# A change to a kernel

A Trainium2 kernel in raw Bass. Each change is traced through the code before it is run; then its result is given, and at the end why.

## The inputs

From the reference program:

~~~python
kernel_name = 'mk_decoder_postln_d2_seqx_r4_f9ab96'
~~~

The reference program's inputs, by name, type and shape:

~~~text
x: float32 [32, 256, 256]
ctx_1024: float32 [32, 256, 256]
mask_BxS2_bf1: bool [32, 256]
L0_attn_Wq: float32 [256, 1024]
L0_attn_bq: float32 [1024]
L0_attn_Wk: float32 [256, 1024]
L0_attn_bk: float32 [1024]
L0_attn_Wv: float32 [256, 1024]
L0_attn_bv: float32 [1024]
L0_attn_Wo: float32 [1024, 256]
L0_attn_bo: float32 [256]
L0_xattn_igate_w: float32 [8, 768]
L0_xattn_igate_b: float32 [8]
L0_xattn_fgate_w: float32 [8, 768]
L0_xattn_fgate_b: float32 [8]
L0_xattn_out_w: float32 [256]
L0_ffn_w_gate: float32 [1024, 256]
L0_ffn_w_up: float32 [1024, 256]
L0_ffn_w_down: float32 [256, 1024]
L1_attn_norm_w: float32 [256]
L1_attn_norm_b: float32 [256]
L1_attn_in_w: float32 [256, 1024]
L1_attn_in_b: float32 [1024]
L1_attn_conv_w: float32 [512, 4]
L1_attn_conv_b: float32 [512]
L1_attn_bc_w: float32 [512, 32]
L1_attn_bc_b: float32 [32]
L1_attn_dtr_w: float32 [512, 16]
L1_attn_dtr_b: float32 [16]
L1_attn_dt_w: float32 [16, 512]
L1_attn_dt_b: float32 [512]
L1_attn_out_w: float32 [512, 256]
L1_attn_out_b: float32 [256]
L1_xattn_Wq: float32 [256, 256]
L1_xattn_bq: float32 [256]
L1_xattn_Wkv: float32 [256, 512]
L1_xattn_bkv: float32 [512]
L1_xattn_Wp: float32 [256, 256]
L1_xattn_bp: float32 [256]
L1_ffn_weight: float32 [256, 256]
~~~

## The kernel

This version passes the check below. Parts that the changes do not touch are left out, as marked.

~~~python
from contextlib import ExitStack
import numpy as np
import concourse.bass as bass
from concourse import mybir
B, S, D = 32, 256, 256
P = 128
TB, KC = S // P, D // P
SLOTS = 2
TURNS = B // SLOTS
AH, AD = 16, 64
POOL = 4
INNER = AH * AD
IC = INNER // P
HC = AH * POOL
MH, MD = 8, 32
FI = 1024
FC = FI // P
CH, CB = 512, 4
NS = 16
TAPS = 4
# ... lines 21 to 33 stand in the diff
    ident = np.eye(P, dtype=f)
    pool = np.zeros((P, TB, POOL), f)
    pool[:, :, 0] = tok == 0
    for c in range(1, POOL):
# ... lines 38 to 54 stand in the diff
        rate = float(f(DT_MAX)) * (n + 1)
        for tokens in np.array_split(np.arange(S), int(np.ceil(rate * S / DECAY_SPAN))):
            mid, end = tokens[len(tokens) // 2], tokens[-1]
            after = np.arange(end + 1, S)
            decu[row, tokens], decc[row, tokens] = np.exp(rate * (tokens - mid)), np.exp(rate * (mid - tokens))
            rep[[n, NS + n], [0, 1], row] = 1.0
            row += 1
            if len(after):
                decu[row, tokens], decc[row, after] = np.exp(rate * (tokens - end)), np.exp(rate * (end - after))
                rep[[n, NS + n], [0, 1], row] = 1.0
                row += 1
# ... lines 66 to 73 stand in the diff
    ALU, ACT, AX = mybir.AluOpType, mybir.ActivationFunctionType, mybir.AxisListType
    MUL, ADD, SUB, MAX, MIN = ALU.mult, ALU.add, ALU.subtract, ALU.max, ALU.min
    V, T, G, A = nc.vector, nc.tensor, nc.gpsimd, nc.scalar
# ... lines 77 to 80 left out
    with ctx:
        ctx.enter_context(nc.allow_non_contiguous_dma(reason="small vectors of the prologue"))
        def sb(name, shape, dt=f32):
            return ctx.enter_context(nc.sbuf_tensor(name, shape, dt))
        def sem(name):
            return ctx.enter_context(nc.semaphore(name))
        PS = ctx.enter_context(nc.psum_tensor("PS", [P, 8, 512], f32))
# ... lines 88 to 96 stand in the diff
        mhalf = sb("mhalf", [P, 16])
        ones8 = sb("ones8", [MH, S])
# ... lines 99 to 116 left out
        bcdW = sb("bcdW", [P, CB, 64])
        bcdb = sb("bcdb", [64, 1])
        dtW = sb("dtW", [64, CH])
        dtb = sb("dtb", [P, CB])
# ... lines 121 to 130 stand in the diff
        w_loaded = sem("w_loaded")
        x_loaded = [sem(f"x_loaded{k}") for k in range(2)]
        raw_loaded = sem("raw_loaded")
        tiles_set = sem("tiles_set")
        pooled = sem("pooled")
        wq_turned = sem("wq_turned")
        wq_kept = sem("wq_kept")
        sum_kept = sem("sum_kept")
        kv_made = sem("kv_made")
        kv_kept = sem("kv_kept")
        keys_made = sem("keys_made")
        keys_kept = sem("keys_kept")
        kbias_made = sem("kbias_made")
        kbias_kept = sem("kbias_kept")
        vals_made = sem("vals_made")
        vals_kept = sem("vals_kept")
        folded_stored = sem("folded_stored")
        gates_turned = sem("gates_turned")
        sign_made = sem("sign_made")
        sign_turned = sem("sign_turned")
# ... lines 151 to 158 left out
        with ExitStack() as early:
            def tmp(name, shape, dt=f32):
                return early.enter_context(nc.sbuf_tensor(name, shape, dt))
# ... lines 162 to 179 left out
            valsT = tmp("valsT", [P, AH, D])
            gw = tmp("gw", [64, 3 * D])
            wraw = tmp("wraw", [P, FC * D])
            wtb = tmp("wtb", [P, FC * D], bf16)
# ... lines 184 to 196 stand in the diff
                G.memset(chmean[:], 1.0 / CH)
                G.memset(mhalf[:], -0.5).then_inc(tiles_set, 1)
# ... lines 199 to 203 left out
            def _(sp):
                sp.wait_ge(tiles_set, 1)
                def load(dst, src):
                    loads[0] += 1
                    sp.dma_start(dst, src).then_inc(w_loaded, 16)
# ... lines 209 to 214 left out
                for t, n in ((Wk, "L0_attn_Wk"), (Wq, "L0_attn_Wq"), (Wva, "L0_attn_Wv"), (Wo, "L0_attn_Wo"),
                             (inW, "L1_attn_in_w"), (cw, "L1_attn_conv_w"), (moW, "L1_attn_out_w"),
                             (Wp, "L1_xattn_Wp"), (sgr, "L1_ffn_weight")):
                    load(t[:], a[n].rearrange("(k p) n -> p k n", p=P))
                for t, n in ((bqT, "L0_attn_bq"), (bkT, "L0_attn_bk"), (bvT, "L0_attn_bv"), (inb, "L1_attn_in_b"),
# ... lines 220 to 232 stand in the diff
                load(bv_b[:], row("L1_xattn_bkv", D))
                load(gw[0:MH, :], a["L0_xattn_igate_w"])
                load(gw[32:32 + MH, :], a["L0_xattn_fgate_w"])
                load(igb[:], col("L0_xattn_igate_b"))
                load(fgb[32:32 + MH, :], col("L0_xattn_fgate_b"))
                load(nwb[:, 0, :], a["L1_attn_norm_w"].rearrange("(k p) -> p k", p=P))
                load(nwb[:, 1, :], a["L1_attn_norm_b"].rearrange("(k p) -> p k", p=P))
                load(bcdW[:, :, 0:32], a["L1_attn_bc_w"].rearrange("(k p) n -> p k n", p=P))
                load(bcdW[:, :, 32:48], a["L1_attn_dtr_w"].rearrange("(k p) n -> p k n", p=P))
# ... lines 242 to 255 stand in the diff
                        sp.wait_ge(tern_made, n)
                    sp.dma_start(wraw[:].rearrange("p (k n) -> p k n", n=wide),
                                 a["L0_ffn_" + name].rearrange("(k p) n -> p k n", p=P)).then_inc(raw_loaded, 16)
                sp.wait_ge(keys_kept, 8)
                sp.dma_start(keys_d.rearrange("b p n -> p b n"),
                             keysS[:].rearrange("p b k h c -> p b (k h c)")).then_inc(folded_stored, 16)
                sp.wait_ge(kbias_kept, 4)
                sp.dma_start(kbias_d.rearrange("(a b) n -> a b n", a=1),
                             kbS.rearrange("p b h c -> p b (h c)")).then_inc(folded_stored, 16)
                sp.wait_ge(vals_kept, 8)
# ... lines 266 to 268 left out
                sp.wait_ge(folded_stored, 16 * (2 + B))
            @block.tensor
            def _(pe):
# ... lines 272 to 300 left out
                for r in range(IC):
                    if r >= 2:
                        pe.wait_ge(keys_kept, r - 1)
                    for u in range(2):
                        rows = slice(AD * u, AD * (u + 1))
# ... lines 306 to 339 left out
                for n in range(3):
# ... lines 341 to 344 left out
                    for half in range(2):
# ... lines 346 to 348 left out
                        for q in range(FC):
                            if n < 2:
                                src = wtb[:, q * D + half * P:q * D + (half + 1) * P]
                            else:
                                src = wtb[:, half * FI + q * P:half * FI + (q + 1) * P]
# ... lines 354 to 356 left out
            def _(act):
# ... lines 358 to 362 left out
                for m in range(4):
                    act.wait_ge(kv_made, m + 1)
                    dst, bias = ((kT, bkT), (vT, bvT))[m // 2]
                    for u in range(4):
                        j = 4 * (m % 2) + u
                        last = A.activation(dst[:, j, :], PS[:, 1 + m, u * P:(u + 1) * P], ACT.Identity,
                                            bias=bias[:, j:j + 1])
# ... lines 370 to 386 left out
                for r in range(IC):
                    act.wait_ge(vals_made, r + 1)
                    at = 1 + 2 * (r % 2)
                    A.activation(valsT[:, 2 * r:2 * r + 2, :], PS[:, at:at + 2, 0:D], ACT.Copy).then_inc(vals_kept, 1)
                for n in range(3):
                    for half in range(2):
                        act.wait_ge(tern_turned, 2 * n + half + 1)
                        at = 2048 * (1 + half)
                        src = banks16[:, at:at + FI]
# ... lines 396 to 402 left out
            def _(dve):
                count = [0]
                def link(ins):
                    count[0] += 1
                    ins.then_inc(pro_dve, 1)
                    dve.wait_ge(pro_dve, count[0])
                dve.wait_ge(tiles_set, 1)
                dve.wait_ge(w_loaded, 16 * loads[0])
                dve.wait_ge(pooled, NX)
                V.tensor_copy(sumT[:], PS[:, 0, 0:KC * P].rearrange("p (k n) -> p k n", k=KC)).then_inc(sum_kept, 1)
# ... lines 413 to 420 stand in the diff
                gps = PS[:, 5, 0:3 * KC * 64].rearrange("p (s k n) -> p s k n", s=3, k=KC)
                V.tensor_copy(gxT[:], gps[:, 0])
                link(V.tensor_copy(gcT[:], gps[:, 1]))
                V.tensor_tensor(gcT[:], gcT[:], gps[:, 2], ADD)
# ... lines 425 to 427 left out
                for n in range(3):
# ... lines 429 to 438 left out
                    V.tensor_tensor(wtb[:], wt1, wraw[:], SUB).then_inc(tern_made, 1)
                    dve.wait_ge(tern_made, n + 1)
        def pair(name, shape, dt=f32):
            return [sb(f"{name}{s}", shape, dt) for s in range(SLOTS)]
# ... lines 443 to 449 stand in the diff
        xT = pair("xT", [P, KC, S])
        cT = pair("cT", [P, KC, S])
        X = pair("X", [P, TB, D])
        XB = pair("XB", [P, TB, D])
# ... lines 454 to 459 left out
        def carve(s, at, *dims):
            n = int(np.prod(dims))
            flat = arena[s][:, at:at + n]
            if len(dims) == 1:
                return flat
            names = " ".join("abcd"[:len(dims)])
            return flat.rearrange(f"p ({names}) -> p {names}", **dict(zip("abcd", dims)))
# ... lines 467 to 475 left out
        GT = [carve(s, 1792, 2, TB, MH) for s in range(SLOTS)]
# ... lines 477 to 503 left out
        XTK = [carve(s, 7440, TB, CH) for s in range(SLOTS)]
        UC = [carve(s, 8464, 2, S) for s in range(SLOTS)]
# ... lines 506 to 519 stand in the diff
            return [sem(n) for n in names]
        x_in = [sem(f"x_in{s}") for s in range(SLOTS)]
        c_in = [sem(f"c_in{s}") for s in range(SLOTS)]
        y_out = [sem(f"y_out{s}") for s in range(SLOTS)]
        (x_turned, x_kept, c_turned, c_kept, sc_made, sc_less_max, sc_exp, att_made, att_turned, att_kept,
         att_out, att_res) = sems("x_turned", "x_kept", "c_turned", "c_kept", "sc_made", "sc_less_max", "sc_exp",
                                  "att_made", "att_turned", "att_kept", "att_out", "att_res")
        ln_var, ln_rstd = sems("ln_var", "ln_rstd")
        x_added = sem("x_added")
        (va_made, x1_ready, x1_turned, x1_kept, gates_made, fx_made, logsig, gm_made, gm_turned, em_made, rm_cast,
         decay_made, decay_masked, qk_made, cc_made, pv_made, hv_made, hr_made, ml_res) = sems(
# ... lines 531 to 533 left out
        (q_made, q_turned, q_kept, gu_made, th_made, gu_used, p2_scaled, p2_shifted, r_made, r_turned, r_kept,
         ff_out, ff_res) = sems("q_made", "q_turned", "q_kept", "gu_made", "th_made", "gu_used", "p2_scaled",
                                "p2_shifted", "r_made", "r_turned", "r_kept", "ff_out", "ff_res")
        (n_made, n_turned, n_kept, xb_made, xp_kept, z_made, z_half, z_tanh, xc_made, xc_tanh, xa_made, bcd_made,
         bcd_kept, dt_raw, dt_low, dt_soft, dt_made, dtm_made, u_made, bc_cast, ab_made, yc_made, y_summed, g_made,
         mo_made, mo_res) = sems(
# ... lines 540 to 553 stand in the diff
        (rep_made, uc_made, ss_made, ss_kept, ss_masked, xa_turned, xa_kept, yf_made) = sems(
            "rep_made", "uc_made", "ss_made", "ss_kept", "ss_masked", "xa_turned", "xa_kept", "yf_made")
        x3_ready = sem("x3_ready")
        dve_chain, act_chain, pool_chain = sem("dve_chain"), sem("act_chain"), sem("pool_chain")
        Y = pair("Y", [P, TB, D])
        PAIR = range(SLOTS)
        def once(eng, what, i, s):
            eng.wait_ge(what, i * SLOTS + (s + 1))
        def nth(eng, what, i, per_turn, n):
            eng.wait_ge(what, i * per_turn + n)
        def settled(eng):
            eng.sem_inc(passed, 1)
# ... lines 566 to 576 left out
        XLOADS, CLOADS = 4 * 16, 2 * 16
        @block.sync
        def _(sp):
            def load_x(s, b):
                sp.dma_start(xin[s][:], x_seq[b]).then_inc(x_in[s], 16)
                sp.dma_start(keys[s][:], keys_d[b].rearrange("p (k n) -> p k n", k=KC)).then_inc(x_in[s], 16)
                sp.dma_start(kbias[s][:], kbias_d[b].rearrange("(a n) -> a n", a=1)).then_inc(x_in[s], 16)
                sp.dma_start(vals[s][:], vals_d[b].rearrange("h c n -> (h c) n")).then_inc(x_in[s], 16)
            def load_c(s, b):
                sp.dma_start(cin[s][:], c_seq[b]).then_inc(c_in[s], 16)
                sp.dma_start(mrow[s][:], a["mask"][b].rearrange("(a n) -> a n", a=1)).then_inc(c_in[s], 16)
            def store(s, b, i):
                once(sp, y_ready, i, s)
                settled(sp)
                sp.dma_start(y_seq[b], Y[s][:]).then_inc(y_out[s], 16)
            for s in PAIR:
                sp.sem_inc(y_out[s], 16)
                load_x(s, s)
                load_c(s, s)
            with sp.Fori(0, TURNS - 1) as i:
                for s in PAIR:
                    once(sp, att_out, i, s)
                    settled(sp)
                    nth(sp, x_added, i, 3 * SLOTS, s + 1)
                    settled(sp)
                    load_x(s, i * SLOTS + (SLOTS + s))
# ... lines 603 to 609 stand in the diff
                    store(s, i * SLOTS + s, i)
            for s in PAIR:
                store(s, B - SLOTS + s, TURNS - 1)
            for s in PAIR:
                sp.wait_ge(y_out[s], 16 * (TURNS + 1))
        @block.gpsimd
        def _(g):
            with g.Fori(0, TURNS) as i:
                def pow_half(s, k):
                    nth(g, ln_var, i, LNS * SLOTS, SLOTS * k + s + 1)
                    G.tensor_tensor(rstd[s][:], rstd[s][:], mhalf[:, 0:TB], ALU.pow).then_inc(ln_rstd, 1)
                def add_bias(s, src, bias):
                    for tb in range(TB):
                        last = G.tensor_tensor(XB[s][:, tb, :], src[s][:, tb, :], bias[:], ADD)
                    last.then_inc(x_added, 1)
# ... lines 625 to 627 left out
                for s in PAIR:
                    g.wait_ge(c_in[s], i * CLOADS + CLOADS)
# ... lines 630 to 671 left out
                    pow_half(s, 4)
# ... lines 673 to 678 stand in the diff
                    pow_half(s, 6)
        @block.scalar
        def _(act):
            K_ACT = 2 * SLOTS
            with act.Fori(0, TURNS) as i:
                count = [0]
                def link(ins):
                    count[0] += 1
                    ins.then_inc(act_chain, 1)
                    act.wait_ge(act_chain, i * K_ACT + count[0])
                def keep(dst, ps, made, kept, s, n=1):
                    once(act, made, i, s)
                    A.activation(dst, ps, ACT.Copy).then_inc(kept, 1)
# ... lines 692 to 714 left out
                for s in PAIR:
                    once(act, em_made, i, s)
                    for r in range(4):
                        nth(act, rm_cast, i, 4 * SLOTS, 4 * s + r + 1)
                        for u in range(2):
# ... lines 720 to 722 left out
                            last = A.activation(DC[s][:, h, S:S + P], ps[:, P:S], ACT.Exp, scale=-1.0,
                                                bias=GT[s][:, 0, 1, h:h + 1])
# ... lines 725 to 733 left out
                for s in PAIR:
                    once(act, p2_scaled, i, s)
                    for tb in range(TB):
                        last = A.activation(P2[s][:, tb, :], P2[s][:, tb, :], ACT.Copy, bias=MAGIC,
                                            scale=small[s][:, 5, tb:tb + 1])
# ... lines 739 to 745 left out
                for s in PAIR:
                    once(act, n_turned, i, s)
                    for kc in range(KC):
                        last = A.activation(xT[s][:, kc, :], bank(s, 0)[:, kc * S:(kc + 1) * S], ACT.Identity,
                                            scale=nwb[:, 0, kc:kc + 1], bias=nwb[:, 1, kc:kc + 1])
                    last.then_inc(n_kept, 1)
                for s in PAIR:
                    once(act, xb_made, i, s)
                    once(act, pads_set, i, s)
                    for c in range(CB):
                        last = A.activation(XP[s][:, c, TAPS - 1:], bank(s, 2, 2)[:, c * S:(c + 1) * S], ACT.Identity,
                                            bias=inb[:, c:c + 1])
# ... lines 758 to 768 left out
                for s in PAIR:
# ... lines 770 to 772 left out
                    A.activation(DT[s], DT[s], ACT.Ln, bias=1.0).then_inc(dt_soft, 1)
                with act.If(branch(act, i)):
                    for s in PAIR:
                        once(act, xa_turned, i, s)
                        A.activation(XTK[s].rearrange("p t n -> p (t n)"), bank(s, 0, 2), ACT.Copy).then_inc(xa_kept, 1)
                    for s in PAIR:
                        once(act, ss_made, i, s)
                        A.activation(SS[s], bank(s, 3)[:, 0:384], ACT.Copy).then_inc(ss_kept, 1)
                    skipped(act, (ab_made, NS * SLOTS))
                with act.Else():
                    for s in PAIR:
                        once(act, dt_made, i, s)
                        for n in range(NS):
                            if n >= 2:
                                nth(act, yc_made, i, NS * SLOTS, NS * s + n - 1)
                            A.activation(AB[s][n % 2][:, :, 1:], DT[s][:, :, 1:], ACT.Exp,
                                         scale=-float(n + 1)).then_inc(ab_made, 1)
                    skipped(act, (xa_kept, SLOTS), (ss_kept, SLOTS))
# ... lines 791 to 815 stand in the diff
                    keep(xT[s][:], turned(s), x5_turned, x5_kept, s)
                assert count[0] == K_ACT, count[0]
        @block.tensor
        def _(pe):
            with pe.Fori(0, TURNS) as i:
# ... lines 821 to 826 left out
                def product(dst, lhs, rhs, n):
                    for k in range(n):
                        last = T.matmul(dst, lhs(k), rhs(k), start=(k == 0), stop=(k == n - 1))
                    return last
                def toks(tb):
                    return slice(tb * P, (tb + 1) * P)
# ... lines 833 to 837 left out
                for s in PAIR:
                    once(pe, x_kept, i, s)
                    for tb in range(TB):
                        dst = bank(s, 1)[:, tb * HC:(tb + 1) * HC]
# ... lines 842 to 860 left out
                for s in PAIR:
                    once(pe, x1_kept, i, s)
                    once(pe, c_kept, i, s)
                    dst = bank(s, 1)[0:64, 0:S]
# ... lines 865 to 965 left out
                with pe.If(branch(pe, i)):
# ... lines 967 to 981 left out
                    for s in PAIR:
                        once(pe, ss_masked, i, s)
                        once(pe, xa_kept, i, s)
                        for c in range(CB):
                            dst = bank(s, 2, 2)[:, c * S:(c + 1) * S]
# ... lines 987 to 991 left out
                with pe.Else():
# ... lines 993 to 995 left out
                    for s in PAIR:
                        once(pe, u_made, i, s)
                        def cast(n):
                            dst = bank(s, 2 + n % 2)
# ... lines 1000 to 1013 left out
                for s in PAIR:
# ... lines 1015 to 1018 left out
                    last.then_inc(mo_made, 1)
                for s in PAIR:
                    once(pe, x4_ready, i, s)
# ... lines 1022 to 1088 stand in the diff
                for s in PAIR:
                    once(pe, ao_kept, i, s)
# ... lines 1091 to 1097 stand in the diff
                for s in PAIR:
                    once(pe, x5_kept, i, s)
                    for tb in range(TB):
                        last = product(bank(s, 3)[:, tb * D:(tb + 1) * D], lambda k: xT[s][:, k, toks(tb)],
                                       lambda k: sgT[:, k, :], KC)
# ... lines 1103 to 1108 stand in the diff
                    count[0] += 1
                    ins.then_inc(dve_chain, 1)
                    dve.wait_ge(dve_chain, i * K_DVE + count[0])
                def ln_stats(s, src):
# ... lines 1113 to 1119 left out
                    V.tensor_scalar(rstd[s][:], mv[s][:, :, 1], EPS, None, ADD).then_inc(ln_var, 1)
# ... lines 1121 to 1326 left out
                for s in PAIR:
                    once(dve, mo_made, i, s)
                    nth(dve, x_added, i, 3 * SLOTS, SLOTS + s + 1)
# ... lines 1330 to 1339 stand in the diff
                        last = V.tensor_tensor(VX[s][:, sb_, :, 0:XD],
# ... lines 1341 to 1357 stand in the diff
                    link(V.reciprocal(OR[s], ps[:, :, :, XD]))
                    for tb in range(TB):
                        last = V.tensor_tensor(AO[s][:, tb], ps[:, tb, :, 0:XD],
# ... lines 1361 to 1367 stand in the diff
                    ln_apply(s, R[s], X[s], 5, x5_ready)
                for s in PAIR:
                    once(dve, y_made, i, s)
                    residual(s, bank(s, 3), X, 6)
# ... lines 1372 to 1392 left out
~~~

## The check

Each version is built for the chip and then run in the instruction-level simulator with its race detector on. The run must end, and the outputs must be finite and agree with the reference within bounds. A version can fail by a data race, a semaphore race, a deadlock, NaN or inf, wrong values, a read of memory that it has not written, or a refusal by the build. The simulator fills memory that was never written with NaN and refuses most reads of bytes that still belong to an earlier tile. The race detector takes semaphore waits and drains, with what follows from them, as order. Queue order serves between TensorE's matmuls and transposes, except in the row-tile case below; on another engine it does not order a compute instruction's write after an earlier compute instruction's read, whatever the distance. It also counts as data races, when nothing orders them, two engines on one PSUM bank and 32-partition quadrant, reads included; two matmuls from different row tiles of one tiling mode into one bank and quadrant; and two Pool instructions in which different Q7 cores both read or both write the same 16 partitions, the cores being counted from each operand's start partition. A wait on an engine's compute instruction covers its earlier compute instructions. Most reads of SBUF or PSUM bytes last written under another tensor's name are refused, padding included.

## Change 1, to the kernel above

~~~diff
--- before.py
+++ after.py
@@ -21,13 +21,15 @@
 DT_MIN, DT_MAX = 0.001, 0.1
 DECAY_SPAN = 68.0
 XH, XD = 16, 16
-QB = 4
+QPIECES, KPIECES = (0, 0, 1, 0, 2, 1), (0, 1, 0, 2, 0, 1)
+SK = len(QPIECES) * XD + 1
+HB = P // XD
 EPS = 1e-5
 MAGIC = 1.5 * 2.0 ** 23
-NEG = -1e30
+NEG = -2.0 ** 100
 LNS = 7
 ARENA = 11536
-K_DVE = 193
+K_DVE = 207
 def constants():
     f = np.float32
     tok = np.arange(S).reshape(TB, P).T
@@ -38,17 +40,10 @@
         pool[:, :, c] = ((tok > 64 * (c - 1)) & (tok <= 64 * c)) / 64.0
     seen = 64 * np.arange(POOL)[None, None, None, :] <= tok[:, :, None, None]
     amask = np.where(np.broadcast_to(seen, (P, TB, AH, POOL)), 0.0, NEG).astype(f)
-    sel = np.zeros((32, 32, P), f)
-    sel[np.arange(32), np.arange(32), :] = 1.0
-    maxrow = np.zeros((XH, QB, P), f)
-    for h in range(XH):
-        maxrow[h, h // 4, 32 * (h % 4) + 16] = 1.0
-    ones17 = np.zeros((1, P), f)
-    ones17[0, 17::32] = 1.0
-    krow = np.zeros((P, 1), f)
-    krow[16::32] = 1.0
-    qrow = np.zeros((P, 1), f)
-    qrow[17::32] = 1.0
+    maxput = np.zeros((P, XH), f)
+    maxput[np.arange(3 * XH), np.arange(3 * XH) % XH] = 1.0
+    maskrow = np.zeros((P, 1), f)
+    maskrow[SK - 1] = 1.0
     decu, decc, rep = np.zeros((P, S)), np.zeros((P, S)), np.zeros((2 * NS, 2, P))
     row = 0
     for n in range(NS):
@@ -66,8 +61,7 @@
     assert row <= P
     decu *= float(f(DT_MAX))
     return {"c_ident": ident, "c_pool": pool.reshape(P, -1), "c_amask": amask.reshape(P, -1),
-            "c_sel": sel.reshape(32, -1), "c_maxrow": maxrow.reshape(XH, -1), "c_ones17": ones17,
-            "c_krow": krow, "c_qrow": qrow, "c_dec": np.hstack([decu, decc]).astype(f),
+            "c_maxput": maxput, "c_maskrow": maskrow, "c_dec": np.hstack([decu, decc]).astype(f),
             "c_rep": rep.reshape(2 * NS, 2 * P).astype(f)}
 def build(nc, a, out):
     f32, bf16 = mybir.dt.float32, mybir.dt.bfloat16
@@ -88,9 +82,9 @@
         ident = sb("ident", [P, P])
         identb = sb("identb", [P, P], bf16)
         amask = sb("amask", [P, TB * HC])
-        sel = sb("sel", [32, 32, P])
-        maxrow = sb("maxrow", [XH, QB, P])
-        ones17 = sb("ones17", [1, P])
+        place = sb("place", [P, 2, 3, HB, SK + 1], bf16)
+        maxput = sb("maxput", [P, XH], bf16)
+        maskrow = sb("maskrow", [P, 1])
         onesrow = sb("onesrow", [1, P])
         onesm = sb("onesm", [P, P])
         chmean = sb("chmean", [P, NS])
@@ -121,10 +115,8 @@
         dec = sb("dec", [P, 2 * S])
         rep = sb("rep", [2 * NS, 2 * P])
         moW = sb("moW", [P, CB, D])
-        wq4 = sb("wq4", [P, KC, QB, P])
-        wk4 = sb("wk4", [P, KC, QB, P])
-        qb4 = sb("qb4", [P, QB])
-        kb4 = sb("kb4", [P, QB])
+        Wqk = sb("Wqk", [P, 2, KC, D])
+        qkb = sb("qkb", [P, 2, KC])
         Wv = sb("Wv", [P, KC, D])
         Wp = sb("Wp", [P, KC, D])
         sgT = sb("sgT", [P, KC, D])
@@ -184,13 +176,12 @@
             sgr = tmp("sgr", [P, 2, D])
             sg1 = tmp("sg1", [P, 2, D])
             wsum = tmp("wsum", [P, 4])
-            krow = tmp("krow", [P, 1])
-            qrow = tmp("qrow", [P, 1])
+            maxput32 = tmp("maxput32", [P, XH])
             block = early.enter_context(nc.Block())
             loads = [0]
             @block.gpsimd
             def _(g):
-                for t in (bcdW, wq4, wk4, qb4, kb4, gw, bcdb):
+                for t in (bcdW, place, gw, bcdb):
                     G.memset(t[:], 0.0)
                 for t in (onesm, onesrow, ones8):
                     G.memset(t[:], 1.0)
@@ -220,13 +211,10 @@
                              (cb, "L1_attn_conv_b"), (dtb, "L1_attn_dt_b")):
                     load(t[:], a[n].rearrange("(k p) -> p k", p=P))
                 load(amask[:], a["c_amask"])
-                load(sel[:], a["c_sel"].rearrange("p (n m) -> p n m", n=32))
-                load(maxrow[:], a["c_maxrow"].rearrange("p (n m) -> p n m", n=QB))
-                load(ones17[:], a["c_ones17"])
-                load(krow[:], a["c_krow"])
+                load(maxput32[:], a["c_maxput"])
+                load(maskrow[:], a["c_maskrow"])
                 load(dec[:], a["c_dec"])
                 load(rep[:], a["c_rep"])
-                load(qrow[:], a["c_qrow"])
                 for t, n in ((bo_b, "L0_attn_bo"), (ob_b, "L1_attn_out_b"), (bp_b, "L1_xattn_bp"),
                              (hw_b, "L0_xattn_out_w")):
                     load(t[:], row(n))
@@ -242,14 +230,10 @@
                 load(bcdb[0:32, :], col("L1_attn_bc_b"))
                 load(bcdb[32:48, :], col("L1_attn_dtr_b"))
                 load(dtW[32:48, :], a["L1_attn_dt_w"])
-                for kc in range(KC):
-                    rows = slice(kc * P, (kc + 1) * P)
-                    for t, n in ((wq4, "L1_xattn_Wq"), (wk4, "L1_xattn_Wkv")):
-                        load(t[:, kc].rearrange("p b (j r) -> p (b j) r", r=32)[:, :, 0:XD],
-                             a[n][rows, 0:D].rearrange("p (h d) -> p h d", d=XD))
-                for j in range(4):
-                    for t, n in ((qb4, "L1_xattn_bq"), (kb4, "L1_xattn_bkv")):
-                        load(t[32 * j:32 * j + XD, :], a[n][0:D].rearrange("(b j d) -> j d b", b=QB, j=4)[j])
+                for t, n in enumerate(("L1_xattn_Wq", "L1_xattn_Wkv")):
+                    load(Wqk[:, t], a[n][:, 0:D].rearrange("(k p) n -> p k n", p=P))
+                for t, n in enumerate(("L1_xattn_bq", "L1_xattn_bkv")):
+                    load(qkb[:, t], a[n][0:D].rearrange("(k p) -> p k", p=P))
                 load(Wv[:], a["L1_xattn_Wkv"][:, D:2 * D].rearrange("(k p) n -> p k n", p=P))
                 for n, (name, wide) in enumerate((("w_gate", D), ("w_up", D), ("w_down", FI))):
                     if n:
@@ -413,8 +397,11 @@
                 V.tensor_copy(identb[:], ident[:])
                 link(V.tensor_scalar(sg1[:], sgr[:], 0.0, -1.0, ALU.is_lt, MUL))
                 V.scalar_tensor_tensor(sg1[:], sgr[:], 0.0, sg1[:], ALU.is_gt, ADD).then_inc(sign_made, 1)
-                V.tensor_tensor(kb4[:], kb4[:], krow[:].broadcast_to([P, QB]), ADD)
-                V.tensor_tensor(qb4[:], qb4[:], qrow[:].broadcast_to([P, QB]), ADD)
+                V.tensor_copy(maxput[:], maxput32[:])
+                for t, pieces in enumerate((QPIECES, KPIECES)):
+                    for n, part in enumerate(pieces):
+                        V.tensor_copy(place[:, t, part, :, XD * n:XD * (n + 1)],
+                                      ident[:].rearrange("p (h d) -> p h d", d=XD))
                 V.tensor_scalar(cw[:], cw[:], 0.5, None, MUL)
                 V.tensor_scalar(cb[:], cb[:], 0.5, None, MUL)
                 dve.wait_ge(gates_turned, 1)
@@ -443,7 +430,7 @@
         xin = pair("xin", [P, TB, D])
         cin = pair("cin", [P, TB, D])
         mrow = pair("mrow", [1, S], mybir.dt.uint8)
-        mneg = pair("mneg", [1, S])
+        MX3 = pair("MX3", [P, TB, P], bf16)
         keys = pair("keys", [P, KC, HC])
         kbias = pair("kbias", [1, HC])
         vals = pair("vals", [HC, D])
@@ -506,14 +493,22 @@
         SS = [carve(s, 8976, 384) for s in range(SLOTS)]
         DMIN = carve(0, 9488, 2)
         DROW = carve(0, 9490, 2)
-        Q4 = [carve(s, 0, QB, S) for s in range(SLOTS)]
-        K4 = [carve(s, 1024, QB, S) for s in range(SLOTS)]
-        VX = [carve(s, 2048, TB, XH, XD + 1) for s in range(SLOTS)]
-        MX = [carve(s, 2592, TB, XH) for s in range(SLOTS)]
-        MT = [carve(s, 2624, S) for s in range(SLOTS)]
-        PT = [[carve(s, 2880 + 512 * k, TB, S) for k in range(2)] for s in range(SLOTS)]
-        OR = [carve(s, 3904, TB, XH) for s in range(SLOTS)]
-        AO = [carve(s, 3936, TB, XH, XD) for s in range(SLOTS)]
+        def half(s, at, n):
+            return carve(s, at, n // 2).bitcast(bf16)
+        QK = [carve(s, 0, 2, KC * S) for s in range(SLOTS)]
+        QKH = [half(s, 1024, 2 * KC * S).rearrange("p (o n) -> p o n", o=2) for s in range(SLOTS)]
+        QKR = [carve(s, 1536, 2, KC * S) for s in range(SLOTS)]
+        QKM = [half(s, 2560, 2 * KC * S).rearrange("p (o n) -> p o n", o=2) for s in range(SLOTS)]
+        QKL = [half(s, 3072, 2 * KC * S).rearrange("p (o n) -> p o n", o=2) for s in range(SLOTS)]
+        STK = [[half(s, 3584 + 2048 * o, XH * S).rearrange("p (h n) -> p h n", h=XH) for o in range(2)]
+               for s in range(SLOTS)]
+        VX = [carve(s, 7680, TB, XH, XD + 1) for s in range(SLOTS)]
+        MX = [carve(s, 8224, TB, XH) for s in range(SLOTS)]
+        MXR = [carve(s, 8256, TB, XH) for s in range(SLOTS)]
+        MT3 = [half(s, 8288, S) for s in range(SLOTS)]
+        PT = [[carve(s, 8416 + 512 * k, TB, S) for k in range(2)] for s in range(SLOTS)]
+        OR = [carve(s, 9440, TB, XH) for s in range(SLOTS)]
+        AO = [carve(s, 9472, TB, XH, XD) for s in range(SLOTS)]
         def bank(s, k, n=1):
             return PS[:, 4 * s + k, :] if n == 1 else PS[:, 4 * s + k:4 * s + k + n, :].rearrange("p b n -> p (b n)")
         def sems(*names):
@@ -540,14 +535,15 @@
             "n_made", "n_turned", "n_kept", "xb_made", "xp_kept", "z_made", "z_half", "z_tanh", "xc_made", "xc_tanh",
             "xa_made", "bcd_made", "bcd_kept", "dt_raw", "dt_low", "dt_soft", "dt_made", "dtm_made", "u_made",
             "bc_cast", "ab_made", "yc_made", "y_summed", "g_made", "mo_made", "mo_res")
-        (x4_ready, x4_turned, x4_kept, q4_made, k4_made, q4_kept, k4_kept, v_made, vx_made, mneg_made, s_made,
-         mx_made, mx_turned, mt_kept, mt_placed, q4_full, st_made, pt_made, xo_made, ao_made, ao_turned, ao_kept,
-         xp_made, xp_res) = sems(
-            "x4_ready", "x4_turned", "x4_kept", "q4_made", "k4_made", "q4_kept", "k4_kept", "v_made", "vx_made",
-            "mneg_made", "s_made", "mx_made", "mx_turned", "mt_kept", "mt_placed", "q4_full", "st_made", "pt_made",
-            "xo_made", "ao_made", "ao_turned", "ao_kept", "xproj_made", "xproj_res")
+        (x4_ready, x4_turned, x4_kept, qk_proj, qk_high, qk_split, v_made, vx_made, mask_placed, placed, stacked,
+         s_made, mx_made, mx3_made, mx_turned, mt_kept, st_made, pt_made, xo_made, ao_made, ao_turned, ao_kept,
+         xproj_made) = sems(
+            "x4_ready", "x4_turned", "x4_kept", "qk_proj", "qk_high", "qk_split", "v_made", "vx_made",
+            "mask_placed", "placed", "stacked", "s_made", "mx_made", "mx3_made", "mx_turned", "mt_kept", "st_made",
+            "pt_made", "xo_made", "ao_made", "ao_turned", "ao_kept", "xproj_made")
         x5_ready, x5_turned, x5_kept, y_made, y_ready = sems("x5_ready", "x5_turned", "x5_kept", "y_made", "y_ready")
         pads_set = sem("pads_set")
+        mx3_clear = sem("mx3_clear")
         passed = sem("passed")
         at_clip = sb("at_clip", [1, 1], mybir.dt.int32)
         least_made, least_turned, flag_made = sems("least_made", "least_turned", "flag_made")
@@ -603,7 +599,7 @@
                 for s in PAIR:
                     once(sp, c_turned, i, s)
                     once(sp, va_made, i, s)
-                    once(sp, mneg_made, i, s)
+                    once(sp, mask_placed, i, s)
                     settled(sp)
                     load_c(s, i * SLOTS + (SLOTS + s))
                 for s in PAIR:
@@ -673,6 +669,16 @@
                 for s in PAIR:
                     once(g, x4_ready, i, s)
                     add_bias(s, X, bp_b)
+                for s in PAIR:
+                    g.wait_ge(c_in[s], i * CLOADS + CLOADS)
+                    once(g, mo_made, i, s)
+                    nth(g, x_added, i, 3 * SLOTS, 3 * SLOTS)
+                    if s:
+                        once(g, mask_placed, i, s - 1)
+                    settled(g)
+                    G.tensor_scalar(STK[s][1][SK - 1:SK], mrow[s][:].unsqueeze(1).broadcast_to([1, XH, S]),
+                                    -NEG, NEG, MUL, ADD).then_inc(mask_placed, 1)
+                once(g, mask_placed, i, SLOTS - 1)
                 for s in PAIR:
                     pow_half(s, 5)
                 for s in PAIR:
@@ -791,25 +797,36 @@
                 for s in PAIR:
                     keep(xT[s][:], turned(s), x4_turned, x4_kept, s)
                 for s in PAIR:
-                    once(act, q4_made, i, s)
-                    for q in range(QB):
-                        last = A.activation(Q4[s][:, q, :], bank(s, 2, 2)[:, q * S:(q + 1) * S], ACT.Identity,
-                                            bias=qb4[:, q:q + 1])
-                    last.then_inc(q4_kept, 1)
-                    once(act, k4_made, i, s)
-                    for q in range(QB):
-                        last = A.activation(K4[s][:, q, :], bank(s, 0, 2)[:, q * S:(q + 1) * S], ACT.Identity,
-                                            bias=kb4[:, q:q + 1])
-                    last.then_inc(k4_kept, 1)
-                for s in PAIR:
-                    keep(MT[s][0:XH], bank(s, 0)[0:XH, 0:S], mx_turned, mt_kept, s)
-                for s in PAIR:
+                    for o in range(2):
+                        nth(act, qk_proj, i, 2 * SLOTS, 2 * s + o + 1)
+                        for dst in (QK, QKH):
+                            for b in range(KC):
+                                last = A.activation(dst[s][:, o, b * S:(b + 1) * S], bank(s, o)[:, b * S:(b + 1) * S],
+                                                    ACT.Identity, bias=qkb[:, o, b:b + 1])
+                        last.then_inc(qk_high, 1)
+                def stack(s, r):
+                    o, pair_ = divmod(r, XH // 2)
+                    nth(act, placed, i, XH * SLOTS, XH * s + r + 1)
+                    rows = SK - o
+                    dst = STK[s][o][0:rows, 2 * pair_:2 * pair_ + 2, :].rearrange("p h n -> p (h n)")
+                    if o == 0:
+                        A.activation(dst, bank(s, r % 4)[0:rows], ACT.Identity, bias=maskrow[0:rows]).then_inc(stacked, 1)
+                    else:
+                        A.activation(dst, bank(s, r % 4)[0:rows], ACT.Copy).then_inc(stacked, 1)
+                def weights(s, h):
+                    nth(act, st_made, i, XH * SLOTS, XH * s + h + 1)
+                    if h >= 2:
+                        nth(act, xo_made, i, XH * SLOTS, XH * s + h - 1)
+                    A.activation(PT[s][h % 2], bank(s, h % 2).rearrange("p (t n) -> p t n", t=TB), ACT.Exp,
+                                 scale=XD ** -0.5).then_inc(pt_made, 1)
+                for s in PAIR:
+                    for r in range(XH):
+                        stack(s, r)
+                for s in PAIR:
+                    once(act, mx_turned, i, s)
+                    A.activation(MT3[s], bank(s, 0).bitcast(bf16)[:, 0:S], ACT.Copy).then_inc(mt_kept, 1)
                     for h in range(XH):
-                        nth(act, st_made, i, XH * SLOTS, XH * s + h + 1)
-                        if h >= 2:
-                            nth(act, xo_made, i, XH * SLOTS, XH * s + h - 1)
-                        A.activation(PT[s][h % 2], bank(s, h % 2).rearrange("p (t n) -> p t n", t=TB), ACT.Exp,
-                                     scale=XD ** -0.5).then_inc(pt_made, 1)
+                        weights(s, h)
                 for s in PAIR:
                     keep(xT[s][:], turned(s), ao_turned, ao_kept, s)
                 for s in PAIR:
@@ -1022,67 +1039,81 @@
                     turn(s, X[s], x4_turned)
                 for s in PAIR:
                     once(pe, x4_kept, i, s)
-                    for q in range(QB):
-                        last = product(bank(s, 2, 2)[:, q * S:(q + 1) * S], lambda k: wq4[:, k, q, :],
-                                       lambda k: xT[s][:, k, :], KC)
-                    last.then_inc(q4_made, 1)
-                    once(pe, mneg_made, i, s)
-                    for q in range(QB):
-                        dst = bank(s, 0, 2)[:, q * S:(q + 1) * S]
-                        for kc in range(KC):
-                            T.matmul(dst, wk4[:, kc, q, :], cT[s][:, kc, :], start=(kc == 0), stop=False)
-                        last = T.matmul(dst, ones17[:], mneg[s][:], start=False, stop=True)
-                    last.then_inc(k4_made, 1)
-                for s in PAIR:
-                    once(pe, q4_kept, i, s)
+                    for o, src in enumerate((xT, cT)):
+                        for b in range(KC):
+                            last = product(bank(s, o)[:, b * S:(b + 1) * S], lambda k: Wqk[:, o, k, b * P:(b + 1) * P],
+                                           lambda k: src[s][:, k, :], KC)
+                        last.then_inc(qk_proj, 1)
+                for s in PAIR:
                     for sb_ in range(TB):
                         last = product(bank(s, 2)[:, sb_ * D:(sb_ + 1) * D], lambda k: cT[s][:, k, toks(sb_)],
                                        lambda k: Wv[:, k, :], KC)
                     last.then_inc(v_made, 1)
-                for s in PAIR:
-                    once(pe, k4_kept, i, s)
-                    once(pe, vx_made, i, s)
-                    for r in range(TB * QB):
-                        tb, j = divmod(r, QB)
-                        if r >= 2:
-                            nth(pe, mx_made, i, TB * QB * SLOTS, TB * QB * s + r - 1)
-                        rows = slice(32 * j, 32 * j + 32)
-                        for q in range(QB):
-                            last = T.matmul(bank(s, 2 * (r % 2), 2)[:, q * S:(q + 1) * S], Q4[s][rows, q, toks(tb)],
-                                            K4[s][rows, q, :], start=True, stop=True)
-                        last.then_inc(s_made, 1)
-                for s in PAIR:
-                    nth(pe, mx_made, i, TB * QB * SLOTS, TB * QB * (s + 1))
-                    settled(pe)
-                    for tb in range(TB):
-                        last = T.transpose(bank(s, 0)[0:XH, toks(tb)], MX[s][:, tb, :], ident[:])
+                def stacks(s, r):
+                    o, pair_ = divmod(r, XH // 2)
+                    if r % (XH // 2) == 0:
+                        nth(pe, qk_split, i, 2 * SLOTS, 2 * s + o + 1)
+                    if r == 1:
+                        nth(pe, qk_high, i, 2 * SLOTS, 2 * s + 2)
+                    if r == 2:
+                        once(pe, vx_made, i, s)
+                    if r >= 4:
+                        nth(pe, stacked, i, XH * SLOTS, XH * s + r - 3)
+                    for u in range(2):
+                        b, j = divmod(2 * pair_ + u, HB)
+                        for part, src in enumerate((QKH, QKM, QKL)):
+                            last = T.matmul(bank(s, r % 4)[0:SK, u * S:(u + 1) * S], place[:, o, part, j, 0:SK],
+                                            src[s][:, o, b * S:(b + 1) * S], start=(part == 0), stop=(part == 2))
+                    last.then_inc(placed, 1)
+                def scores_of(s, h):
+                    if h == 0:
+                        nth(pe, stacked, i, XH * SLOTS, XH * (s + 1))
+                        once(pe, mask_placed, i, s)
+                    if h >= 4:
+                        nth(pe, mx_made, i, XH * SLOTS, XH * s + h - 3)
+                    for tb in range(TB):
+                        last = T.matmul(bank(s, h % 4)[:, tb * S:(tb + 1) * S], STK[s][0][0:SK, h, toks(tb)],
+                                        STK[s][1][0:SK, h, :], start=True, stop=True)
+                    last.then_inc(s_made, 1)
+                def turn_maxima(s):
+                    once(pe, mx3_made, i, s)
+                    for tb in range(TB):
+                        last = T.transpose(bank(s, 0).bitcast(bf16)[:, toks(tb)], MX3[s][:, tb, :], identb[:])
                     last.then_inc(mx_turned, 1)
-                for s in PAIR:
-                    once(pe, mt_kept, i, s)
-                    for q in range(QB):
-                        last = T.matmul(bank(s, 2, 2)[:, q * S:(q + 1) * S], maxrow[:, q, :], MT[s][0:XH],
-                                        start=True, stop=True)
-                    last.then_inc(mt_placed, 1)
-                for s in PAIR:
-                    once(pe, q4_full, i, s)
-                    def shifted(h):
-                        rows = slice(32 * (h % 4), 32 * (h % 4) + 32)
-                        if h >= 2:
-                            nth(pe, pt_made, i, XH * SLOTS, XH * s + h - 1)
-                        for sb_ in range(TB):
-                            last = T.matmul(bank(s, h % 2)[:, sb_ * S:(sb_ + 1) * S], K4[s][rows, h // 4, toks(sb_)],
-                                            Q4[s][rows, h // 4, :], start=True, stop=True)
-                        last.then_inc(st_made, 1)
-                    shifted(0)
-                    shifted(1)
-                    for h in range(XH):
-                        nth(pe, pt_made, i, XH * SLOTS, XH * s + h + 1)
-                        for tb in range(TB):
-                            last = product(bank(s, 2 + tb)[:, h * (XD + 1):(h + 1) * (XD + 1)],
-                                           lambda k: PT[s][h % 2][:, k, toks(tb)], lambda k: VX[s][:, k, h, :], TB)
-                        last.then_inc(xo_made, 1)
-                        if h + 2 < XH:
-                            shifted(h + 2)
+                def shifted(s, h):
+                    if h == 0:
+                        once(pe, mt_kept, i, s)
+                    if h >= 2:
+                        nth(pe, pt_made, i, XH * SLOTS, XH * s + h - 1)
+                    for sb_ in range(TB):
+                        dst = bank(s, h % 2)[:, sb_ * S:(sb_ + 1) * S]
+                        T.matmul(dst, STK[s][1][0:SK, h, toks(sb_)], STK[s][0][0:SK, h, :], start=True, stop=False)
+                        last = T.matmul(dst, maxput[:, h:h + 1].broadcast_to([P, P]), MT3[s], start=False, stop=True)
+                    last.then_inc(st_made, 1)
+                def weighted(s, h):
+                    nth(pe, pt_made, i, XH * SLOTS, XH * s + h + 1)
+                    for tb in range(TB):
+                        last = product(bank(s, 2 + tb)[:, h * (XD + 1):(h + 1) * (XD + 1)],
+                                       lambda k: PT[s][h % 2][:, k, toks(tb)], lambda k: VX[s][:, k, h, :], TB)
+                    last.then_inc(xo_made, 1)
+                for r in range(XH):
+                    stacks(0, r)
+                for r in range(XH):
+                    stacks(1, r)
+                    scores_of(0, r)
+                turn_maxima(0)
+                for h in range(XH):
+                    scores_of(1, h)
+                    shifted(0, h)
+                    if h:
+                        weighted(0, h - 1)
+                weighted(0, XH - 1)
+                turn_maxima(1)
+                for h in range(XH):
+                    shifted(1, h)
+                    if h:
+                        weighted(1, h - 1)
+                weighted(1, XH - 1)
                 for s in PAIR:
                     once(pe, ao_made, i, s)
                     turn(s, AO[s].rearrange("p t h d -> p t (h d)"), ao_turned)
@@ -1091,7 +1122,7 @@
                     for tb in range(TB):
                         last = product(bank(s, 1)[:, tb * D:(tb + 1) * D], lambda k: xT[s][:, k, toks(tb)],
                                        lambda k: Wp[:, k, :], KC)
-                    last.then_inc(xp_made, 1)
+                    last.then_inc(xproj_made, 1)
                 for s in PAIR:
                     once(pe, x5_ready, i, s)
                     turn(s, X[s], x5_turned)
@@ -1103,6 +1134,9 @@
                     last.then_inc(y_made, 1)
         @block.vector
         def _(dve):
+            for s in PAIR:
+                V.memset(MX3[s][:], 0.0).then_inc(mx3_clear, 1)
+            dve.wait_ge(mx3_clear, SLOTS)
             with dve.Fori(0, TURNS) as i:
                 count = [0]
                 def link(ins):
@@ -1330,10 +1364,13 @@
                     residual(s, bank(s, 2), XB, 4)
                 for s in PAIR:
                     ln_apply(s, R[s], X[s], 4, x4_ready)
-                for s in PAIR:
-                    dve.wait_ge(c_in[s], i * CLOADS + CLOADS)
-                    V.tensor_scalar(mneg[s][:], mrow[s][:], -NEG, NEG, MUL, ADD).then_inc(mneg_made, 1)
-                for s in PAIR:
+                def split(s, o):
+                    nth(dve, qk_high, i, 2 * SLOTS, 2 * s + o + 1)
+                    link(V.tensor_tensor(QKR[s][:, o], QK[s][:, o], QKH[s][:, o], SUB))
+                    link(V.tensor_copy(QKM[s][:, o], QKR[s][:, o]))
+                    V.tensor_tensor(QKL[s][:, o], QKR[s][:, o], QKM[s][:, o], SUB).then_inc(qk_split, 1)
+                for s in PAIR:
+                    split(s, 0)
                     once(dve, v_made, i, s)
                     V.memset(VX[s][:, :, :, XD:XD + 1], 1.0)
                     for sb_ in range(TB):
@@ -1341,17 +1378,17 @@
                                                bank(s, 2)[:, sb_ * D:(sb_ + 1) * D].rearrange("p (h d) -> p h d", d=XD),
                                                bv_b[:].rearrange("p (h d) -> p h d", d=XD), ADD)
                     last.then_inc(vx_made, 1)
-                for s in PAIR:
-                    for r in range(TB * QB):
-                        tb, j = divmod(r, QB)
-                        nth(dve, s_made, i, TB * QB * SLOTS, TB * QB * s + r + 1)
-                        V.tensor_reduce(MX[s][:, tb].rearrange("p (q j) -> p j q", j=4)[:, j],
-                                        bank(s, 2 * (r % 2), 2).rearrange("p (q n) -> p q n", q=QB), axis=AX.X, op=MAX,
-                                        negate=True).then_inc(mx_made, 1)
-                for s in PAIR:
-                    once(dve, mt_placed, i, s)
-                    V.tensor_tensor(Q4[s].rearrange("p q n -> p (q n)"), bank(s, 2, 2),
-                                    Q4[s].rearrange("p q n -> p (q n)"), ADD).then_inc(q4_full, 1)
+                    split(s, 1)
+                for s in PAIR:
+                    for h in range(XH):
+                        nth(dve, s_made, i, XH * SLOTS, XH * s + h + 1)
+                        V.tensor_reduce(MX[s][:, :, h], bank(s, h % 4).rearrange("p (t n) -> p t n", t=TB), axis=AX.X,
+                                        op=MAX, negate=True).then_inc(mx_made, 1)
+                    nth(dve, mx_made, i, XH * SLOTS, XH * (s + 1))
+                    link(V.tensor_copy(MX3[s][:, :, 0:XH], MX[s]))
+                    link(V.tensor_tensor(MXR[s], MX[s], MX3[s][:, :, 0:XH], SUB))
+                    link(V.tensor_copy(MX3[s][:, :, XH:2 * XH], MXR[s]))
+                    V.tensor_tensor(MX3[s][:, :, 2 * XH:3 * XH], MXR[s], MX3[s][:, :, XH:2 * XH], SUB).then_inc(mx3_made, 1)
                 for s in PAIR:
                     nth(dve, xo_made, i, XH * SLOTS, XH * (s + 1))
                     ps = PS[:, 4 * s + 2:4 * s + 4, 0:XH * (XD + 1)].rearrange("p t (h d) -> p t h d", h=XH)
@@ -1361,7 +1398,7 @@
                                                OR[s][:, tb].unsqueeze(2).broadcast_to([P, XH, XD]), MUL)
                     last.then_inc(ao_made, 1)
                 for s in PAIR:
-                    once(dve, xp_made, i, s)
+                    once(dve, xproj_made, i, s)
                     nth(dve, x_added, i, 3 * SLOTS, 2 * SLOTS + s + 1)
                     residual(s, bank(s, 1), XB, 5)
                 for s in PAIR:
~~~

### Trace

1. Hunks in order.
- Constants: `SK` = 6·16+1 = 97, `HB` = 8, `NEG` = -2^100, `K_DVE` 193 to 207.
- `sel`, `maxrow`, `ones17`, `krow`, `qrow` go. `place`, `maxput`, `maskrow`, `Wqk`, `qkb` come.
- Prologue: loads, memset and copies for those names.
- `mneg` goes, `MX3` comes, and the arena has a new layout.
- Semaphores: `qk_proj`, `qk_high`, `qk_split`, `mask_placed`, `placed`, `stacked`, `mx3_made`, `mx3_clear`.
- Sync waits `mask_placed`. Pool writes the mask row.
- ACT: projections, stacks, `MT3`, weights. PE: stacks, scores, maxima, shifted, weighted. DVE: `split`, maxima in three parts.

2. Space. The removed names free sel 16384, maxrow 2048, ones17 512, wq4 and wk4 8192, mneg 2048 bytes and small ones. The added ones take place 2·3·8·98·2 = 9408, Wqk 4096, MX3 1024 and small ones. The total shrinks.
Arena words: QK 0-1024, QKH to 1536, QKR to 2560, QKM to 3072, QKL to 3584, STK to 5632 and 7680, VX (544) to 8224, MX to 8256, MXR to 8288, MT3 (128) to 8416, PT to 9440, OR to 9472, AO to 9984. `ARENA` is 11536, and no two views overlap.

3. Counts. `split` has 2 links over 4 calls, 8; the maxima have 3 links over 2 slots, 6. 193+14 = 207. ACT gains no link. The semaphore tuple has 23 names on each side.

4. Are removed names still used? `xp_made` is renamed at its printed users. `sel` has no user in the removed or printed lines. Some PE lines such as 1000 to 1013 are left out, so its absence there cannot be read from the page.

5. Values of the stack. `place[p,t,part,j,16n+d]` is 1 where p = 16j+d and piece n is `part`. For head 9, `divmod(9, 8)` gives b=1, j=1: rows 144 to 159 of the projection, which is head 9. The six row groups multiply as hh, hm, mh, hl, lh, mm, so the sum keeps near fp32 accuracy. `place` is memset on Pool before `tiles_set`, and DVE waits `tiles_set` and `w_loaded` before copying. Column 96 stays zero, so Q row 96 is 0 plus `maskrow` = 1. K row 96 comes from Pool: 1·2^100-2^100 = 0, or -2^100, exact in bf16. No NaN source is left in 97 rows.

6. Maxima. `MX` is [P,2,16], negated. `MX3` holds three bf16 pieces in columns 0-47 and the memset zeros beyond. The memsets are waited on by `mx3_clear` ≥ 2 before the loop. Each transpose gives piece rows by token, and `MT3` takes all 128 partitions. `maxput[:, h]` is 1 at h, 16+h, 32+h, so each key partition gets minus the maximum of its query. A fully masked row gives -2^100+2^100 = 0, finite. The bf16 transpose writes 128 columns at unit step, even, starting on a word: legal by the Trainium skill's PSUM page. Both shifted matmuls on one half bank run start=True then start=False, and the other half starts only after the first is complete, so its bit clearing harms nothing.

7. PSUM reuse in one slot. Projections use banks 0 and 1, V bank 2. Stack r=0 (bank 0) waits `qk_split` 2s+1, which follows `qk_high` 2s+1. r=1 waits `qk_high` 2s+2. r=2 waits `vx_made`. r=3 uses bank 3, whose earlier users lie before `x4_kept`, itself behind DVE's `x4_ready`. r=4 waits `stacked` 16s+1, and r=15 waits 16s+12, the stack of r=11 in that bank. Scores h=0 wait all 16 stacks; h=4 waits `mx_made` 16s+1. `turn_maxima` waits `mx3_made`, behind all reductions. `shifted` h=0 waits `mt_kept`; h=1 uses bank 1, already reduced; h=2 waits `pt_made` 16s+1. `weighted` uses banks 2 and 3, clear since `mx3_made`. Ordered throughout.

8. Can it lock? ACT does all projections, then stacks of slot 0, then slot 1, then `MT3` and weights. PE runs stacks(0), then stacks(1,r) with scores(0,r). At r=4 PE needs `mx_made` 1. DVE reaches it after `split(1,1)`, which needs only `qk_high` 4 and V, all issued before the stacks. Then `turn_maxima(0)` needs DVE's slot 0 maxima only. At h=2 `shifted(0,2)` needs `pt_made` 1. ACT's weights(0,2) needs `xo_made` 1, from `weighted(0,0)`, issued at h=1. scores(1,4) needs `mx_made` 17, with DVE free to reduce slot 1. At the end `weighted(0,15)` waits `pt_made` 16, then `turn_maxima(1)` waits `mx3_made` 2, and ACT reaches `mx_turned` of slot 1 after weights(0,15). No cycle.

9. The Pool write. Output starts at partition 96, input at 0, so core 0 writes partitions that core 6 writes in `add_bias`. The Trainium skill's GPSIMD page warns that consecutive Pool instructions are no barrier between cores. The code waits `x_added` at 6i+6, whose last increment follows both `add_bias` calls and everything before. Slot 1 also waits slot 0's mask, and `once(g, mask_placed, i, SLOTS - 1)` stands before `pow_half(s, 5)`. On reads, core 0 reads partition 0, as always. SBUF only, start 96 is quadrant-aligned.

10. Does that write hit live arena bytes? Words 5632-7680 belong earlier to the mixer. `x_added` 6 comes after `x4_ready` of both slots, and `mo_made` is waited on too, so PE's last arena reads are done. ACT writes rows 0:96 of the same view, disjoint from row 96.

11. `mrow` reload: sync waits `mask_placed` for that slot, so the read is over. Pool's `c_in` wait at 32(i+1) precedes that reload, so later increments cannot meet it early.

12. Same-engine hazards on DVE. QKR, QKM, MX3 and MXR are each linked before their reader; `MX` is waited via `mx_made` 16(s+1). The next turn's writes over QKL, STK, PT or MX3 come after `y_made`, behind all PE reads. Pool ends the turn with `pow_half(s, 6)`, after `ln_var` behind `y_made`. ACT starts with data from PE, itself behind `x5_ready`. The wider arena overlap is covered.

13. Weighing. No fault on the printed lines. The riskiest new access is Pool's cross-core mask row, closed by `nth(g, x_added, i, 3 * SLOTS, 3 * SLOTS)` and the following `mask_placed` wait. Residual doubt lies in unseen users of `sel` and of the arena. The forecast is a pass.

Verdict before the run: it passes the check (chance of passing: 77 in 100).

### Result

The version passed the check.

## Why change 1 passed

A near version failed with a data race:

~~~text
RaceCondition: Serialization hazard (Pool instruction with Q7 core 6 writing SBUF partitions 96-111 then Pool instruction with Q7 core 0 writing SBUF partitions 96-111): the earlier instruction is Pool instruction #64 and engine Pool is only synchronized with Pool instructions through #60 when the current instruction issues; two Q7 cores both reading, or both writing, the same 16 SBUF partitions at the same time can corrupt data and hang the Pool engine (seen on trn2 hardware). Make the Pool engine wait for the earlier instruction's completion before it issues the current one.
Earlier instruction:
[cut]
~~~

From that version to this one:

~~~diff
--- before.py
+++ after.py
@@ -673,7 +673,11 @@
                     g.wait_ge(c_in[s], i * CLOADS + CLOADS)
                     once(g, mo_made, i, s)
+                    nth(g, x_added, i, 3 * SLOTS, 3 * SLOTS)
+                    if s:
+                        once(g, mask_placed, i, s - 1)
                     settled(g)
                     G.tensor_scalar(STK[s][1][SK - 1:SK], mrow[s][:].unsqueeze(1).broadcast_to([1, XH, S]),
                                     -NEG, NEG, MUL, ADD).then_inc(mask_placed, 1)
+                once(g, mask_placed, i, SLOTS - 1)
                 for s in PAIR:
                     pow_half(s, 5)
~~~

The riskiest access is Pool's write of `STK[s][1][SK - 1:SK]`: SK = 97, so the operand starts at partition 96. By the settled rule on Pool operands, Q7 core 0 writes that row. In a full-height `add_bias`, core 6 writes partitions 96-111.

The passing version has `nth(g, x_added, i, 3 * SLOTS, 3 * SLOTS)`. The value is 6i+6, the last of a turn's six `x_added` increments. It comes from the last `add_bias(s, X, bp_b)` and covers Pool's earlier instructions.

The near version lacked that wait. Its message reports core 6 writing partitions 96-111, then core 0 writing them, with Pool synchronized only through #60 while the earlier instruction is #64. `c_in` and `mo_made` say nothing about the four newest adds. The earlier instruction is likely the last of them, since 61 to 64 is four; the message does not name the line.

The repair also orders the masks with one another and puts `once(g, mask_placed, i, SLOTS - 1)` before `pow_half(s, 5)`. Whether each of those two is needed alone is not run; the printed chain from `mask_placed` through `scores_of` to `ln_var` already puts that `pow_half` later. The rule comes from the message, and the Trainium skill's GPSIMD page warns likewise that consecutive Pool instructions are no barrier between cores.

On a chip. No chip run of this version is shown, and a pass in the simulator leaves that open.

The trace in hindsight. The forecast was right. Step 9 decided it: output at partition 96, core 0 against core 6, closed by the `x_added` wait at 6i+6. The arena sums (9984 of 11536), `K_DVE` (193+14 = 207) and the semaphore values recount correctly. Step 4 left users of `sel` open, and steps 10 and 12 rested partly on left-out mixer lines for the arena's earlier users; the pass shows no fault there on the paths that the run executed. No second fault was named.

To carry over. When a change adds a Pool instruction whose operand starts at a partition other than its neighbours' start, count the Q7 cores from that start and, where different cores would both read or both write the same 16 partitions, find a wait or an explicit drain that covers the earlier Pool instruction's completion, as a semaphore from another engine may not cover it.
